# A change to a kernel

A Trainium2 kernel in raw Bass. Each change is traced through the code before it is run; then its result is given, and at the end why.

## The inputs

From the reference program:

~~~python
kernel_name = 'mk_gnn_ffn_d1_gnn_r8_7a2eb6'
~~~

The reference program's inputs, by name, type and shape:

~~~text
x: float32 [1250, 1024]
src: int32 [40000]
dst: int32 [40000]
L0_gnn_W_self0: float32 [1024, 1024]
L0_gnn_W_neigh0: float32 [1024, 1024]
L0_gnn_b0: float32 [1024]
L0_gnn_W_self1: float32 [1024, 1024]
L0_gnn_W_neigh1: float32 [1024, 1024]
L0_gnn_b1: float32 [1024]
L0_ffn_rw1: float32 [1024, 1024]
L0_ffn_rb1: float32 [1024]
L0_ffn_rw2: float32 [1024, 8]
L0_ffn_rb2: float32 [8]
L0_ffn_ew1: float32 [8, 1024, 256]
L0_ffn_eb1: float32 [8, 256]
L0_ffn_ew2: float32 [8, 256, 1024]
L0_ffn_eb2: float32 [8, 1024]
~~~

## The kernel

This version passes the check below. Parts that the changes do not touch are left out, as marked.

~~~python
from contextlib import ExitStack
import concourse.bass as bass
from concourse import mybir
F32 = mybir.dt.float32
F32R = mybir.dt.float32r
BF16 = mybir.dt.bfloat16
F16 = mybir.dt.float16
I32 = mybir.dt.int32
U16 = mybir.dt.uint16
ALU = mybir.AluOpType
ACT = mybir.ActivationFunctionType
AX = mybir.AxisListType
ds = bass.ds
N = 1250
D = 1024
P = 125
NT = N // P
KT = D // 128
E = 40000
NCH = E // P
G = 4
W = 25
NW = N // W
KW = NT * W
SPAN = 1024
# ... lines 26 to 31 stand in the diff
HID = 256
TOP = 2
M = 256
# ... lines 35 to 41 stand in the diff
    deepest = max(lag for lag, _ in stages)
    loops = (n - deepest - 1) // 2
    def plain(t):
        for lag, part in stages:
            if 0 <= t - lag < n:
# ... lines 47 to 49 left out
    with e.Fori(0, loops) as r:
# ... lines 51 to 58 left out
def build(nc, I, out):
    ctx = ExitStack()
    with ctx:
        prog = {k: [] for k in ("sync", "scalar", "vector", "gpsimd", "tensor")}
        def on(engine):
            return prog[engine].append
        def sem(name):
            return ctx.enter_context(nc.semaphore(name))
        top = nc.sbuf_base + (-nc.sbuf_base) % 32
        R_H, R_A, R_ACC, R_SLAB, R_WORK = (top + x for x in (0, 80000, 130016, 155040, 179616))
        R_CONST = R_WORK + 25344
        class Region:
            def __init__(self, at):
                self.at = at
# ... lines 73 to 79 left out
        C = Region(R_CONST)
        ident = C("ident", [128, 128], F32)
        ones = C("ones", [128, 128], F32)
        bias = C("bias", [128, 3, KT], F32)
        ones_r = C("ones_r", [P, 128], F32R)
        rw2 = C("rw2", [128, KT, NX], F32)
        mv = C("mv", [P, 2, 2], F32)
        stats = C("stats", [P, 2, 2, 6], F32)
        rstd = C("rstd", [P, 2, 4], F32)
        epst = C("epst", [128, 1], F32)
        logit = C("logit", [P, NT, NX], F32)
        flagi = C("flagi", [1, 8], I32)
        H = Region(R_H)
        h_hi = H("h_hi", [128, KT, N], F32R)
        h_lo = H("h_lo", [128, KT, N], F32R)
        adj = Region(R_A)("adj", [P, NT, N], F32R)
        adj_f = adj[:].bitcast(F32)
        S = Region(R_WORK)
        src_hot = S("src_hot", [P, 2, G, P], BF16)
        key_hot = S("key_hot", [P, 2, G, KW], BF16)
        seq_i = S("seq_i", [P, KW], I32)
        seq16 = S("seq16", [P, KW], F16)
        dcol = S("dcol", [P, NCH], F32)
        scol = S("scol", [P, NCH + G], F32)
        key = S("key", [P, NCH + G], F32)
# ... lines 105 to 107 left out
        junk = S("junk", [P, NCH], F32)
        src_now = S("src_now", [P, 2, G], F32)
        key_now = S("key_now", [P, 2, G], F32)
        counted = S("counted", [P, 2, KW], F32)
# ... lines 112 to 115 left out
        window = S("window", [P, FAST], F32)
# ... lines 117 to 119 left out
        col = S("col", [P, 16], F32)
        assert S.at <= R_CONST
        S = Region(R_ACC + 16384)
# ... lines 123 to 126 left out
        S = Region(R_CONST + 3072)
        tabj = S("tabj", [1, FAST], I32)
        tabc = S("tabc", [1, FAST], I32)
        L = Region(R_ACC)
        xn = L("xn", [P, 2, D], F32)
        xin = L("xin", [P, 2, D], F32)
        L = Region(R_SLAB)
        w_raw = L("w_raw", [128, 2, KT, 128], F32)
        w_hi = L("w_hi", [128, 2, KT, 128], F32R)
        w_lo = L("w_lo", [128, 2, KT, 128], F32R)
        L = Region(R_WORK)
        yT = L("yT", [128, N], F32)
        self_part = L("self_part", [128, N], F32)
        dinv_row = L("dinv_row", [128, N], F32)
        y_hi = L("y_hi", [P, NT, 128], F32R)
        y_lo = L("y_lo", [P, NT, 128], F32R)
        L = Region(R_ACC)
# ... lines 144 to 150 stand in the diff
        rb2b = S("rb2b", [P, NX], F32)
        eb1c = S("eb1c", [128, NX * HK], F32)
        ids_i = S("ids_i", [128, NS * SUB], I32)
        id_now = S("id_now", [128, 2, SUB], I32)
        slot_now = S("slot_now", [P, 2, TOP], I32)
# ... lines 156 to 159 left out
        S = Region(R_WORK)
        before = S("before", [P, P], F32)
# ... lines 162 to 174 left out
        first = S("first", [P, NX], F32)
# ... lines 176 to 181 left out
        S = Region(R_H)
# ... lines 183 to 194 left out
        gate_T = S("gate_T", [NX, N], F32)
        eb2 = S("eb2", [NX, D], F32)
        assert S.at <= R_WORK
        S = Region(R_WORK)
        o_rows = S("o_rows", [128, 2, SUB, D], F32)
        assert S.at <= R_CONST
        S = Region(R_H)
        pick = S("pick", [P, 2, TOP, D], F32)
        r_rows = S("r_rows", [P, 2, D], F32)
# ... lines 204 to 210 stand in the diff
        s_id = sem("s_id")
        s_rb2 = sem("s_rb2")
        s_ones = sem("s_ones")
        s_none = sem("s_none")
        s_small = [sem(f"s_small{i}") for i in range(6)]
        def wait_apart(e, sem, value):
            e.wait_ge(sem, value)
            e.sem_inc(s_none, 1)
        @on("gpsimd")
        def _(e):
            e.memset(ident[:], 0.0).then_inc(s_id, 1)
# ... lines 222 to 227 left out
        def _(e):
            e.dma_start(s_rows[:], I["src"].rearrange("(t p n) -> p t n", p=80, n=P)).then_inc(s_small[1], 16)
            for b, name in enumerate(("L0_gnn_b0", "L0_gnn_b1", "L0_ffn_rb1")):
                e.dma_start(bias[:, b, :], I[name].rearrange("(k p) -> p k", p=128),
                            allow_slow_non_contiguous=True).then_inc(s_small[3 + b], 16)
# ... lines 233 to 237 left out
        s_etp = sem("s_etp")
# ... lines 239 to 241 left out
        def _(e):
            e.dma_start(d_rows[:], I["dst"].rearrange("(t p n) -> p t n", p=80, n=P)).then_inc(s_small[0], 16)
            e.dma_start(d_seq[:], I["dst"].rearrange("(p n) -> p n", p=P)).then_inc(s_seq, 16)
            e.wait_ge(s_dn, 1)
            e.dma_start(d_next[0:P - 1, :], I["dst"][1:1 + (P - 1) * NCH].rearrange("(p n) -> p n", p=P - 1)).then_inc(s_next, 16)
            e.dma_start(d_next[P - 1:P, 0:NCH - 1], I["dst"][1 + (P - 1) * NCH:E].rearrange("(p n) -> p n", p=1)).then_inc(s_next, 16)
# ... lines 248 to 263 left out
        def _(e):
# ... lines 265 to 269 left out
            def link(ins):
                n[0] += 1
                ins.then_inc(s_tb, 1)
                e.wait_ge(s_tb, n[0])
# ... lines 274 to 302 left out
            e.wait_ge(s_etp, 4)
            link(e.tensor_copy(first_, ps[0:NW, 4, 0:1]))
            link(e.scalar_tensor_tensor(out=o, in0=first_, scalar=-float(G), in1=c0, op0=ALU.mult, op1=ALU.add))
            e.sem_inc(s_ecast, 1)
            e.wait_ge(s_etp, 5)
            link(e.tensor_copy(dd, ps[0:NW, 4, 8:9]))
            link(e.tensor_scalar(past[:], step_n[0:NW, :], first_, None, ALU.is_ge))
            link(e.tensor_scalar(past_d[:], past[:], dd, None, ALU.mult))
            e.sem_inc(s_ecast, 1)
            e.wait_ge(s_next, 32)
            e.wait_ge(s_seq, 16)
            link(e.tensor_tensor(junk[:], d_seq[:], d_next[:], ALU.is_gt))
            link(e.tensor_reduce(col[:, 8:9], junk[:], AX.X, ALU.add))
            e.sem_inc(s_ecast, 1)
# ... lines 317 to 327 stand in the diff
        @on("tensor")
        def _(e):
            e.wait_ge(s_id, 2)
            e.wait_ge(s_ones, 1)
            def turn(i, rows):
                e.wait_ge(s_ecast, i + 1)
                for t in range(4):
                    mm = e.transpose(ps[0:P, i, 80 * t:80 * t + 80], rows[:, t, :], ident[0:80, 0:80])
                mm.then_inc(s_etp, 1)
            turn(0, d_rowf)
            e.wait_ge(s_tb, 1)
            for bank, row in ((2, 0), (3, P - 1)):
                mm = e.matmul(ps[0:NW, bank, 0:NCH], ident[0:P, row:row + 1].to_broadcast([P, NW]), dcol[:],
# ... lines 341 to 354 left out
        def split_slab(e, u, loaded, value, done):
            wait_apart(e, loaded, value)
            e.tensor_copy(w_hi[:, u, :, :], w_raw[:, u, :, :]).then_inc(done, 1)
        def rest_slab(e, u, done, value):
            e.wait_ge(done, value)
            e.tensor_tensor(w_lo[:, u, :, :], w_raw[:, u, :, :], w_hi[:, u, :, :].bitcast(F32), ALU.subtract).then_inc(done, 1)
        def product(e, bank, u, wait, full):
            for c, (a, w) in enumerate(COLS):
                wait(c)
                passes = ((w_hi, h_hi), (w_hi, h_lo), (w_lo, h_hi))
                n = 0
                for k in range(KT):
                    for wt, ht in passes:
                        n += 1
                        mm = e.matmul(ps[:, bank + c, 0:w], wt[:, u, k, :], ht[:, k, a:a + w],
# ... lines 370 to 376 stand in the diff
            w_ok = [sem(f"{tag}_wok{u}") for u in range(2)]
            @on("sync")
            def _(e):
                loadable(e)
                for u, w in enumerate((w_neigh, w_self)):
                    e.dma_start(w_raw[:, u, :, :], view(w)[:, :, 0:128]).then_inc(w_in[u], 16)
# ... lines 383 to 394 stand in the diff
            x_in = [sem(f"{tag}_in{u}") for u in range(2)]
            st = sem(f"{tag}_st")
            sq = sem(f"{tag}_sq")
            xr = sem(f"{tag}_xr")
            tp = sem(f"{tag}_tp")
            hi = sem(f"{tag}_hi")
            lo = sem(f"{tag}_lo")
# ... lines 402 to 404 left out
            def _(e):
                free(e)
                e.sem_inc(xr, 2)
                def load(i, u):
                    e.dma_start(rows(i, u), src[ds(i * P, P), :]).then_inc(x_in[u], 16)
                def store(i, u):
                    e.wait_ge(xr, i + 3)
                    e.dma_start(t_out[ds(i * P, P), :], xn[:, u, :]).then_inc(t_st[u], 16)
# ... lines 413 to 477 left out
            def _(e):
# ... lines 479 to 481 left out
                def head(i, u, q):
                    e.wait_ge(xr, i + 3)
                    for g in range(2):
# ... lines 485 to 488 left out
                        mm.then_inc(tp, 1)
                pipeline(e, NT, (0, head))
            if kept is not None:
                @on("gpsimd")
                def _(e):
                    def add(i, u, q):
                        e.wait_ge(xr, i + 3)
                        e.tensor_tensor(rows(i, u), rows(i, u), xn[:, u, :], ALU.add).then_inc(sm, 1)
                    pipeline(e, NT, (0, add))
            return dict(lo=(lo, 2 * NT + 4), t_st=t_st, sm=(sm, NT + 2))
        ln0 = layer_norm("ln0", I["x"], lambda e: None)
        s_az = sem("s_az")
        s_acc = sem("s_acc")
# ... lines 502 to 589 stand in the diff
        def sums(e, ones_, adj_):
            for c, (a, w) in enumerate(COLS):
                for k in range(NT):
                    mm = e.matmul(ps[:, 3 + c, 0:w], ones_, adj_[:, k, a:a + w], start=(k == 0), stop=(k == NT - 1))
                mm.then_inc(s_deg, 1)
# ... lines 595 to 600 stand in the diff
            with e.If(big):
                sums(e, ones[0:P, :], adj_f)
            with e.Else():
                e.sem_inc(s_deg, 3)
        @on("vector")
        def _(e):
            for c, (a, w) in enumerate(COLS):
                e.wait_ge(s_deg, c + 1)
                e.tensor_reduce(col[0:1, 10 + c:11 + c], ps[0:1, 3 + c, 0:w], AX.X, ALU.max).then_inc(s_big, 1)
            e.wait_ge(s_big, 3)
            e.tensor_reduce(col[0:1, 13:14], col[0:1, 10:13], AX.X, ALU.max).then_inc(s_big, 1)
            e.wait_ge(s_big, 4)
            e.tensor_scalar(col[0:1, 14:15], col[0:1, 13:14], EXACT, None, ALU.is_ge).then_inc(s_big, 1)
            e.wait_ge(s_big, 5)
# ... lines 615 to 624 stand in the diff
            agg_out = sem(f"{tag}_aggout")
            t_full = sem(f"{tag}_tfull")
            t_hi = sem(f"{tag}_thi")
            t_free = sem(f"{tag}_tfree")
            sp_free = sem(f"{tag}_spfree")
            u_done = sem(f"{tag}_udone")
# ... lines 631 to 637 stand in the diff
            def _(e):
                with e.Fori(1, KT) as m:
                    for u, w in enumerate((w_neigh, w_self)):
                        e.wait_ge(w_ok[u], 2 * m)
                        e.dma_start(w_raw[:, u, :, :], view(w)[:, :, ds(m * 128, 128)]).then_inc(w_in[u], 16)
            @on("gpsimd")
            def _(e):
                with e.Fori(1, KT) as m:
                    for u, full, n in ((0, x_full, 3 * m), (1, z_full, 6 * m - 3)):
                        e.wait_ge(full, n)
                        split_slab(e, u, w_in[u], 16 * m + 16, w_ok[u])
                        rest_slab(e, u, w_ok[u], 2 * m + 1)
# ... lines 650 to 656 stand in the diff
                def neigh(m):
                    e.wait_ge(w_ok[0], 2 * m + 2)
                    product(e, 0, 0, lambda c: e.wait_ge(x_free, 3 * m + c + 1), x_full)
                def own(m):
                    e.wait_ge(w_ok[1], 2 * m + 2)
                    product(e, 3, 1, lambda c: e.wait_ge(agg_out, 3 * m + c + 1), z_full)
                def turn(n0, source, partitions, width):
                    for g, (t, n) in enumerate(GROUPS):
                        e.wait_ge(t_free, n0 + g // 2)
                        for i in range(n):
# ... lines 667 to 717 stand in the diff
                        e.activation(yT[:, a:a + w], ps[:, c, 0:w], ACT.Copy).then_inc(x_free, 1)
                def own(m):
                    for c, (a, w) in enumerate(COLS):
                        e.wait_ge(z_full, 6 * m + c + 1)
                        wait_apart(e, sp_free, 3 * m + c + 1)
                        e.activation(self_part[:, a:a + w], ps[:, 3 + c, 0:w], ACT.Identity,
                                     bias=bias[:, b, ds(m, 1)]).then_inc(own_out, 1)
                def high(m):
                    for g, (t, n) in enumerate(GROUPS):
                        e.wait_ge(t_full, T * m + g + 1)
# ... lines 728 to 750 stand in the diff
                step(0, first=True)
# ... lines 752 to 759 stand in the diff
                def low(m):
                    for g, (t, n) in enumerate(GROUPS):
                        e.wait_ge(t_hi, 3 * m + g + 1)
# ... lines 763 to 770 stand in the diff
                        e.wait_ge(agg_out, 3 * m + c + 1 + 3)
                        e.tensor_tensor(layer_out[:, a:a + w], layer_out[:, a:a + w], self_part[:, a:a + w], ALU.add)\
                            .then_inc(u_done, 1)
                        e.wait_ge(u_done, 3 * m + c + 1)
                        e.sem_inc(sp_free, 1)
                def residual(m):
                    e.wait_ge(x_in, 16 * m + 16)
                    e.wait_ge(st, 16 * m + 16)
                    for g, (t, n) in enumerate(GROUPS):
                        e.wait_ge(t_full, T * m + 3 + g + 1)
                        e.tensor_tensor(x2_slab[:, t:t + n, :], ps[0:P, 6 + g % 2, 0:128 * n].rearrange("p (k n) -> p k n", k=n),
# ... lines 782 to 842 stand in the diff
        rw1_view = I["L0_ffn_rw1"].rearrange("(k p) n -> p k n", p=128)
        @on("sync")
        def _(e):
            e.dma_start(rw2[:], I["L0_ffn_rw2"].rearrange("(k p) n -> p k n", p=128)).then_inc(s_small[2], 16)
            for u in range(2):
                e.wait_ge(l1["w_ok"][u], 2 * KT)
                e.dma_start(w_raw[:, u, :, :], rw1_view[:, :, 128 * u:128 * u + 128]).then_inc(r_in[u], 16)
        @on("gpsimd")
        def _(e):
            e.wait_ge(l1["z_full"][0], 6 * (KT - 1) + 3)
            for u in range(2):
                split_slab(e, u, r_in[u], 16, r_ok)
                rest_slab(e, u, r_ok, 2 * u + 1)
        ln2 = layer_norm("ln2", x2_d, lambda e: e.wait_ge(l1["st"], 16 * KT + 16), t_d, x2_all)
# ... lines 857 to 862 left out
        def _(e):
            with e.Fori(1, KT // 2) as q:
                for u in range(2):
                    e.wait_ge(r_ok, 4 * q + 2 * u - 2)
                    e.dma_start(w_raw[:, u, :, :], rw1_view[:, :, ds(q * 256 + 128 * u, 128)]).then_inc(r_in[u], 16)
        @on("gpsimd")
        def _(e):
            with e.Fori(1, KT // 2) as q:
                for u in range(2):
                    e.wait_ge(r_full, 6 * q + 3 * u)
                    split_slab(e, u, r_in[u], 16 * q + 16, r_ok)
                    rest_slab(e, u, r_ok, 4 * q + 2 * u + 1)
# ... lines 875 to 908 left out
        def _(e):
            normed(e)
            e.memset(hidden[:, 0, :], 0.0).then_inc(r_zero, 1)
            e.wait_ge(r_log, KT + 2)
        b_st = sem("b_st")
        @on("sync")
        def _(e):
            e.wait_ge(*ln2["sm"])
            e.dma_start(r_d.rearrange("(t p) n -> p t n", p=P), x2_all[:]).then_inc(b_st, 16)
# ... lines 918 to 954 left out
            def link(ins):
                n[0] += 1
                ins.then_inc(g_v, 1)
                e.wait_ge(g_v, n[0])
# ... lines 959 to 1139 left out
        bank = lambda g: ps[:, g % 2, :].rearrange("p (k n) -> p k n", k=2)
# ... lines 1141 to 1152 left out
            def rows(s, u, q, groups=range(4)):
                for g in groups:
                    e.wait_ge(m_tx, 4 * s + g + 1 + 8)
                    e.activation(group(xt_hi, u, g), bank(g), ACT.Copy).then_inc(m_xhi, 1)
# ... lines 1157 to 1184 left out
            def rows(s, u, q, groups=range(4)):
                for g in groups:
                    e.wait_ge(m_xhi, 4 * s + g + 1)
                    e.tensor_tensor(group(xt_lo, u, g), bank(g), group(xt_hi, u, g).bitcast(F32), ALU.subtract).then_inc(m_xlo, 1)
# ... lines 1189 to 1275 left out
                def _(e, parts=parts):
                    for part in parts:
                        part(e)
# ... lines 1279 to 1295 left out
~~~

## The check

Each version is built for the chip and then run in the instruction-level simulator with its race detector on. The run must end, and the outputs must be finite and agree with the reference within bounds. A version can fail by a data race, a semaphore race, a deadlock, NaN or inf, wrong values, a read of memory that it has not written, or a refusal by the build. The simulator fills memory that was never written with NaN and refuses most reads of bytes that still belong to an earlier tile. The race detector takes semaphore waits and drains, with what follows from them, as order. Queue order serves between TensorE's matmuls and transposes, except in the row-tile case below; on another engine it does not order a compute instruction's write after an earlier compute instruction's read, whatever the distance. It also counts as data races, when nothing orders them, two engines on one PSUM bank and 32-partition quadrant, reads included; two matmuls from different row tiles of one tiling mode into one bank and quadrant; and two Pool instructions in which different Q7 cores both read or both write the same 16 partitions, the cores being counted from each operand's start partition. A wait on an engine's compute instruction covers its earlier compute instructions. Most reads of SBUF or PSUM bytes last written under another tensor's name are refused, padding included.

## Change 1, to the kernel above

~~~diff
--- before.py
+++ after.py
@@ -26,6 +26,8 @@
 EXACT = 4096.0
 FAST = NCH // G + NW
 ROUNDS = NCH // G
+SLOTS = 2 * KT
+LEAD = 2
 GROUPS = ((0, 4), (4, 4), (8, 2))
 COLS = ((0, 418), (418, 416), (834, 416))
 NX = 8
@@ -35,7 +37,6 @@
 NS = (TOP * N + NX * (M - 1)) // M
 SUB = M // 128
 HK = HID // 128
-H_IN = 4
 EPS = 1e-5
 ROUND = 1.5 * 2.0 ** 23
 def pipeline(e, n, *stages):
@@ -144,7 +145,11 @@
         layer_out = L("layer_out", [128, N], F32)
         x_slab = L("x_slab", [P, NT, 128], F32)
         x2_slab = L("x2_slab", [P, NT, 128], F32)
-        h_in = Region(R_ACC + 5024)("h_in", [128, H_IN, N], F32)
+        L = Region(R_ACC)
+        yT0 = L("yT0", [128, N], F32)
+        self0 = L("self0", [128, N], F32)
+        y_hi0 = L("y_hi0", [P, NT, 128], F32R)
+        y_lo0 = L("y_lo0", [P, NT, 128], F32R)
         x2_all = Region(R_A)("x2_all", [P, NT, D], F32)
         hidden = Region(R_ACC + 8192)("hidden", [128, 2, N], F32)
         S = Region(R_CONST + 3072)
@@ -204,7 +209,8 @@
         y_rows = S("y_rows", [P, 2, D], F32)
         ps = ctx.enter_context(nc.psum_tensor("ps", [128, 8, 512], F32))
         o_d = nc.dram_tensor("o_d", (NS * M, D), F32, kind="Internal").ap()
-        h1_d = nc.dram_tensor("h1_d", (KT, 128, N), F32, kind="Internal").ap()
+        y_d = nc.dram_tensor("y_d", (KT, 2, P, NT, 128), F32, kind="Internal").ap()
+        self_d = nc.dram_tensor("self_d", (KT, 128, N), F32, kind="Internal").ap()
         x2_d = nc.dram_tensor("x2_d", (N, D), F32, kind="Internal").ap()
         t_d = nc.dram_tensor("t_d", (N, D), F32, kind="Internal").ap()
         r_d = nc.dram_tensor("r_d", (N, D), F32, kind="Internal").ap()
@@ -317,11 +323,13 @@
             e.wait_ge(s_etp, 6)
             link(e.tensor_scalar(window[:], ps[0:P, 5, 0:FAST], -float(SPAN), float(SPAN), ALU.mult, ALU.add))
             link(e.tensor_scalar(tabj[:], ps[0:1, 5, 0:FAST], 1.0, None, ALU.subtract))
+            e.wait_ge(s_etp, 7)
+            link(e.tensor_scalar(col[0:1, 14:15], ps[0:1, 4, 16:17], 0.0, None, ALU.is_gt))
+            link(e.tensor_copy(flagi[:, 0:1], col[0:1, 14:15]))
+            link(e.tensor_scalar(col[0:1, 13:14], col[0:1, 14:15], float(NCH), None, ALU.mult))
             link(e.scalar_tensor_tensor(out=junk[0:1, 0:FAST], in0=step_n[0:1, :], scalar=float(G),
                                         in1=ps[0:1, 5, 256:256 + FAST], op0=ALU.mult, op1=ALU.add))
-            link(e.tensor_scalar(tabc[:], junk[0:1, 0:FAST], float(NCH), None, ALU.min))
-            e.wait_ge(s_etp, 7)
-            link(e.tensor_scalar(flagi[:, 0:1], ps[0:1, 4, 16:17], 0.0, None, ALU.is_equal))
+            link(e.tensor_scalar(tabc[:], junk[0:1, 0:FAST], col[0:1, 13:14], float(NCH), ALU.max, ALU.min))
             link(e.memset(col[:, 9:10], 0.0))
             link(e.memset(col[:, 15:16], -float(SPAN)))
             e.tensor_copy(ones_r[:], ones[0:P, :]).then_inc(s_tab, 1)
@@ -370,7 +378,7 @@
                                       start=(n == 1), stop=(n == 3 * KT))
                 mm.then_inc(full, 1)
         view = lambda w: w.rearrange("(k p) n -> p k n", p=128)
-        def first_slabs(tag, w_self, w_neigh, loadable, splittable):
+        def first_slabs(tag, w_self, w_neigh, loadable, splittable, split=2):
             x_full = sem(f"{tag}_xfull")
             z_full = sem(f"{tag}_zfull")
             w_in = [sem(f"{tag}_win{u}") for u in range(2)]
@@ -383,12 +391,12 @@
             @on("gpsimd")
             def _(e):
                 splittable(e)
-                for u in range(2):
+                for u in range(split):
                     split_slab(e, u, w_in[u], 16, w_ok[u])
                     rest_slab(e, u, w_ok[u], 1)
             return w_self, w_neigh, x_full, z_full, w_in, w_ok
         nothing = lambda e: None
-        slabs0 = first_slabs("l0", I["L0_gnn_W_self0"], I["L0_gnn_W_neigh0"], nothing, nothing)
+        slabs0 = first_slabs("l0", I["L0_gnn_W_self0"], I["L0_gnn_W_neigh0"], nothing, nothing, 1)
         def layer_norm(tag, src, free, t_out=None, kept=None):
             rows = (lambda i, u: kept[:, ds(i, 1), :].rearrange("p a n -> p (a n)")) if kept is not None else \
                 (lambda i, u: xin[:, u, :])
@@ -502,88 +510,205 @@
         @on("gpsimd")
         def _(e):
             e.memset(adj_f, 0.0).then_inc(s_az, 1)
-        now = sem("now")
-        hot = sem("hot")
-        prod = sem("prod")
-        out_ = sem("out_")
-        took = sem("took")
-        moved = sem("moved")
         class Counts:
-            def scalar(e, n, u, c, base):
-                wait_apart(e, hot, n + 1)
+            def __init__(self, tag):
+                self.now = sem(f"{tag}_now")
+                self.hot = sem(f"{tag}_hot")
+                self.prod = sem(f"{tag}_prod")
+                self.out = sem(f"{tag}_out")
+                self.took = sem(f"{tag}_took")
+            def start(self, e):
+                e.sem_inc(self.hot, 2)
+                e.sem_inc(self.prod, 2)
+                e.sem_inc(self.out, 1)
+                e.sem_inc(self.took, 2)
+            def place(self, e, n, u, c, base):
+                wait_apart(e, self.hot, n + 1)
                 e.activation(src_now[:, u, :], scol[:, ds(c, G)], ACT.Copy)
-                e.activation(key_now[:, u, :], key[:, ds(c, G)], ACT.Identity, bias=base).then_inc(now, 1)
-            def evict(e, n, u):
-                e.wait_ge(took, n + 1)
-                wait_apart(e, prod, n + 3)
-                e.activation(counted[:, u, :], ps[0:P, u, 0:KW], ACT.Copy).then_inc(out_, 1)
-            def vector(e, n, u):
-                e.wait_ge(now, n + 1)
-                e.wait_ge(prod, n + 1)
+                e.activation(key_now[:, u, :], key[:, ds(c, G)], ACT.Identity, bias=base).then_inc(self.now, 1)
+            def evict(self, e, n, u):
+                e.wait_ge(self.took, n + 1)
+                wait_apart(e, self.prod, n + 3)
+                e.activation(counted[:, u, :], ps[0:P, 6, 0:KW], ACT.Copy).then_inc(self.out, 1)
+            def rows(self, e, n, u):
+                e.wait_ge(self.now, n + 1)
+                e.wait_ge(self.prod, n + 1)
                 for g in range(G):
                     e.tensor_scalar(src_hot[:, u, g, :], seq16[:, 0:P], src_now[:, u, g:g + 1], None, ALU.is_equal)
                 for g in range(G):
                     ins = e.tensor_scalar(key_hot[:, u, g, :], seq16[:], key_now[:, u, g:g + 1], None, ALU.is_equal)
-                ins.then_inc(hot, 1)
-            def tensor(e, n, u):
-                e.wait_ge(hot, n + 3)
-                e.wait_ge(out_, n + 1)
+                ins.then_inc(self.hot, 1)
+            def multiply(self, e, n, u):
+                e.wait_ge(self.hot, n + 3)
+                e.wait_ge(self.out, n + 1)
                 for g in range(G):
-                    mm = e.matmul(ps[0:P, u, 0:KW], src_hot[:, u, g, :], key_hot[:, u, g, :], start=(g == 0), stop=(g == G - 1))
-                mm.then_inc(prod, 1)
-            def gpsimd(e, n, u, j):
-                e.wait_ge(out_, n + 3)
-                wait_apart(e, took, n + 2)
+                    mm = e.matmul(ps[0:P, 6, 0:KW], src_hot[:, u, g, :], key_hot[:, u, g, :], start=(g == 0), stop=(g == G - 1))
+                mm.then_inc(self.prod, 1)
+            def add(self, e, n, u, j):
+                e.wait_ge(self.out, n + 2)
+                wait_apart(e, self.took, n + 2)
                 cols = adj_f[:, :, ds(j * W, W)]
-                e.tensor_tensor(cols, counted[:, u, :].rearrange("p (t w) -> p t w", t=NT), cols, ALU.add).then_inc(took, 1)
+                e.tensor_tensor(cols, counted[:, u, :].rearrange("p (t w) -> p t w", t=NT), cols, ALU.add).then_inc(self.took, 1)
         def window_of(e, s):
             return e.value_load(tabj[0:1, ds(s, 1)], min_val=0, max_val=NW - 1)
         def chunk_of(e, s):
             return e.value_load(tabc[0:1, ds(s, 1)], min_val=0, max_val=NCH)
-        def fast(engine, e):
-            pipeline(e, FAST, *dict(
-                scalar=((0, lambda s, u, q: Counts.scalar(e, s, u, chunk_of(e, s), window[:, ds(s, 1)])),
-                        (2, lambda s, u, q: Counts.evict(e, s, u))),
-                vector=((0, lambda s, u, q: Counts.vector(e, s, u)),),
-                tensor=((0, lambda s, u, q: Counts.tensor(e, s, u)),),
-                gpsimd=((0, lambda s, u, q: Counts.gpsimd(e, s, u, window_of(e, s))),))[engine])
-        def full(engine, e):
-            base = col[:, 9:10]
-            with e.Fori(0, NW) as j:
-                n = j * ROUNDS
-                pipeline(e, ROUNDS, *dict(
-                    scalar=((0, lambda s, u, q: Counts.scalar(e, n + s, u, s * G, base)),
-                            (2, lambda s, u, q: Counts.evict(e, n + s, u))),
-                    vector=((0, lambda s, u, q: Counts.vector(e, n + s, u)),),
-                    tensor=((0, lambda s, u, q: Counts.tensor(e, n + s, u)),),
-                    gpsimd=((0, lambda s, u, q: Counts.gpsimd(e, n + s, u, j)),))[engine])
-                if engine == "scalar":
-                    wait_apart(e, now, n + ROUNDS)
-                    e.activation(base, base, ACT.Identity, bias=col[:, 15:16]).then_inc(moved, 1)
-                    e.wait_ge(moved, j + 1)
-        def both(engine):
+        moved = sem("moved")
+        any_order, by_order = Counts("any"), Counts("sorted")
+        def unsorted(engine):
             @on(engine)
             def _(e):
                 e.wait_ge(s_tab, 1)
                 e.wait_ge(s_az, 1)
                 if engine == "tensor":
-                    e.sem_inc(hot, 2)
-                    e.sem_inc(prod, 2)
-                    e.sem_inc(out_, 2)
-                    e.sem_inc(took, 2)
+                    any_order.start(e)
+                    by_order.start(e)
+                base = col[:, 9:10]
                 flag = e.value_load(flagi[0:1, 0:1], min_val=0, max_val=1)
                 with e.If(flag):
-                    fast(engine, e)
+                    with e.Fori(0, NW) as j:
+                        n = j * ROUNDS
+                        pipeline(e, ROUNDS, *dict(
+                            scalar=((0, lambda s, u, q: any_order.place(e, n + s, u, s * G, base)),
+                                    (2, lambda s, u, q: any_order.evict(e, n + s, u))),
+                            vector=((0, lambda s, u, q: any_order.rows(e, n + s, u)),),
+                            tensor=((0, lambda s, u, q: any_order.multiply(e, n + s, u)),),
+                            gpsimd=((0, lambda s, u, q: any_order.add(e, n + s, u, j)),))[engine])
+                        if engine == "scalar":
+                            wait_apart(e, any_order.now, n + ROUNDS)
+                            e.activation(base, base, ACT.Identity, bias=col[:, 15:16]).then_inc(moved, 1)
+                            e.wait_ge(moved, j + 1)
                     if engine == "gpsimd":
-                        e.wait_ge(took, FAST + 2)
+                        e.wait_ge(any_order.took, NW * ROUNDS + 2)
                 with e.Else():
-                    full(engine, e)
-                    if engine == "gpsimd":
-                        e.wait_ge(took, NW * ROUNDS + 2)
-                if engine == "gpsimd":
-                    e.sem_inc(s_acc, 1)
+                    e.sem_inc(s_none, 1)
         for engine in ("scalar", "vector", "gpsimd", "tensor"):
-            both(engine)
+            unsorted(engine)
+        assert FAST == SLOTS * KT + LEAD
+        _, _, x_full, z_full, w_in, w_ok = slabs0
+        x_free = sem("x_free")
+        own_out = sem("own_out")
+        t_full = sem("t_full")
+        t_hi = sem("t_hi")
+        t_free = sem("t_free")
+        y_st = sem("y_st")
+        TURNS = {9: 0, 12: 1, 15: 2}
+        def high_group(e, g, out):
+            t, n = GROUPS[g]
+            return out[:, t:t + n, :], ps[0:P, 7, 0:128 * n].rearrange("p (k n) -> p k n", k=n)
+        def tiles(e, body):
+            with e.Fori(0, KT - 1) as m:
+                body(m, False)
+            body(KT - 1, True)
+        @on("tensor")
+        def _(e):
+            e.wait_ge(*ln0["lo"])
+            e.sem_inc(x_free, 3)
+            e.sem_inc(own_out, 3)
+            e.sem_inc(z_full, 3)
+            e.sem_inc(t_free, 1)
+            def body(m, last):
+                for t in range(SLOTS):
+                    own, k = divmod(t, KT)
+                    if k == 0:
+                        e.wait_ge(w_ok[own], 2 * m + 2)
+                    for p, (wt, ht) in enumerate(((w_hi, h_hi), (w_hi, h_lo), (w_lo, h_hi))):
+                        for c, (a, w) in enumerate(COLS):
+                            if k == 0 and p == 0:
+                                e.wait_ge((x_free, own_out)[own], 3 * m + c + 1)
+                            mm = e.matmul(ps[:, 3 * own + c, 0:w], wt[:, own, k, :], ht[:, k, a:a + w],
+                                          start=(k == 0 and p == 0), stop=(k == KT - 1 and p == 2))
+                            if k == KT - 1 and p == 2:
+                                mm.then_inc((x_full, z_full)[own], 1)
+                    if t in TURNS:
+                        g = TURNS[t]
+                        e.wait_ge(x_free, 3 * m + 6)
+                        e.wait_ge(t_free, 3 * m + g + 1)
+                        i0, n = GROUPS[g]
+                        for i in range(n):
+                            mm = e.transpose(ps[0:P, 7, 128 * i:128 * i + 128], yT0[:, P * (i0 + i):P * (i0 + i + 1)], ident[:])
+                        mm.then_inc(t_full, 1)
+                    by_order.multiply(e, SLOTS * m + t, t % 2)
+            tiles(e, body)
+            for n in range(SLOTS * KT, FAST):
+                by_order.multiply(e, n, n % 2)
+        @on("scalar")
+        def _(e):
+            e.wait_ge(s_small[3], 16)
+            e.wait_ge(*ln0["lo"])
+            def place(s, u):
+                by_order.place(e, s, u, chunk_of(e, s), window[:, ds(s, 1)])
+            for s in range(LEAD):
+                place(s, s % 2)
+            def body(m, last):
+                for t in range(SLOTS):
+                    place(SLOTS * m + t + LEAD, t % 2)
+                    by_order.evict(e, SLOTS * m + t, t % 2)
+                    if t == KT - 1:
+                        for c, (a, w) in enumerate(COLS):
+                            e.wait_ge(x_full, 3 * m + c + 1)
+                            e.activation(yT0[:, a:a + w], ps[:, c, 0:w], ACT.Copy).then_inc(x_free, 1)
+                    if t in TURNS:
+                        if TURNS[t] == 0:
+                            e.wait_ge(y_st, 48 * m + 16)
+                        e.wait_ge(t_full, 3 * m + TURNS[t] + 1)
+                        to, bank = high_group(e, TURNS[t], y_hi0)
+                        e.activation(to, bank, ACT.Copy).then_inc(t_hi, 1)
+                    if t == SLOTS - 1:
+                        for c, (a, w) in enumerate(COLS):
+                            wait_apart(e, z_full, 3 * m + c + 1 + 3)
+                            e.activation(self0[:, a:a + w], ps[:, 3 + c, 0:w], ACT.Identity,
+                                         bias=bias[:, 0, ds(m, 1)]).then_inc(own_out, 1)
+            tiles(e, body)
+            for n in range(SLOTS * KT, FAST):
+                by_order.evict(e, n, n % 2)
+        @on("vector")
+        def _(e):
+            for s in range(LEAD):
+                by_order.rows(e, s, s % 2)
+            def body(m, last):
+                for t in range(SLOTS):
+                    by_order.rows(e, SLOTS * m + t + LEAD, t % 2)
+                    if t in TURNS:
+                        e.wait_ge(t_hi, 3 * m + TURNS[t] + 1)
+                        to, bank = high_group(e, TURNS[t], y_lo0)
+                        e.tensor_tensor(to, bank, high_group(e, TURNS[t], y_hi0)[0].bitcast(F32),
+                                        ALU.subtract).then_inc(t_free, 1)
+            tiles(e, body)
+        @on("gpsimd")
+        def _(e):
+            def body(m, last):
+                for t in range(SLOTS):
+                    s = SLOTS * m + t
+                    by_order.add(e, s, t % 2, window_of(e, s))
+                    if t == 1:
+                        e.wait_ge(z_full, 3 * m + 3)
+                        split_slab(e, 1, w_in[1], 16 * m + 16, w_ok[1])
+                    if t == 4:
+                        rest_slab(e, 1, w_ok[1], 2 * m + 1)
+                    if t == KT + 1 and not last:
+                        e.wait_ge(x_full, 3 * m + 3)
+                        split_slab(e, 0, w_in[0], 16 * m + 32, w_ok[0])
+                    if t == KT + 4 and not last:
+                        rest_slab(e, 0, w_ok[0], 2 * m + 3)
+            tiles(e, body)
+            for n in range(SLOTS * KT, FAST):
+                by_order.add(e, n, n % 2, window_of(e, n))
+            e.wait_ge(by_order.took, FAST + 2)
+            e.sem_inc(s_acc, 1)
+        @on("sync")
+        def _(e):
+            e.sem_inc(y_st, 16)
+            with e.Fori(1, KT) as m:
+                for u, w in enumerate((I["L0_gnn_W_neigh0"], I["L0_gnn_W_self0"])):
+                    e.wait_ge(w_ok[u], 2 * m)
+                    e.dma_start(w_raw[:, u, :, :], view(w)[:, :, ds(m * 128, 128)]).then_inc(w_in[u], 16)
+                e.wait_ge(t_free, 3 * m + 1)
+                for i, t in enumerate((y_hi0, y_lo0)):
+                    e.dma_start(y_d[ds(m - 1, 1), i].rearrange("a p t n -> p (a t) n"),
+                                t[:].bitcast(F32)).then_inc(y_st, 16)
+                e.wait_ge(own_out, 3 * m + 3)
+                e.dma_start(self_d[ds(m - 1, 1)].rearrange("a p n -> p (a n)"), self0[:]).then_inc(y_st, 16)
         s_deg = sem("s_deg")
         s_big = sem("s_big")
         s_drow = sem("s_drow")
@@ -595,6 +720,7 @@
         @on("tensor")
         def _(e):
             e.wait_ge(s_acc, 1)
+            e.wait_ge(own_out, 3 * KT + 3)
             sums(e, ones_r[:], adj)
             e.wait_ge(s_big, 6)
             big = e.value_load(flagi[0:1, 1:2], min_val=0, max_val=1)
@@ -615,10 +741,87 @@
             e.tensor_copy(flagi[:, 1:2], col[0:1, 14:15]).then_inc(s_big, 1)
             e.wait_ge(s_deg, 6)
             for c, (a, w) in enumerate(COLS):
-                e.tensor_scalar(self_part[:, a:a + w], ps[:, 3 + c, 0:w], 1.0, None, ALU.max).then_inc(s_drow, 1)
+                e.tensor_scalar(yT[:, a:a + w], ps[:, 3 + c, 0:w], 1.0, None, ALU.max).then_inc(s_drow, 1)
                 e.wait_ge(s_drow, 2 * c + 1)
-                e.reciprocal(dinv_row[:, a:a + w], self_part[:, a:a + w]).then_inc(s_drow, 1)
-        def layer(tag, slabs, b, last, free, h_ready, own_ready, meanwhile=None):
+                e.reciprocal(dinv_row[:, a:a + w], yT[:, a:a + w]).then_inc(s_drow, 1)
+        z2_full = sem("z2_full")
+        part_done = sem("part_done")
+        u_done = sem("u_done")
+        h_h = sem("h_h")
+        h_l = sem("h_l")
+        y_in = [sem(f"y_in{u}") for u in range(2)]
+        held = ((y_hi0, y_lo0, self0), (y_hi, y_lo, self_part))
+        h_row = lambda t, k: t[:, ds(k, 1), :].rearrange("p a n -> p (a n)")
+        def aggregate(e, banks, parts, big, ready, full):
+            def sums(parts, adj_):
+                for c, (a, w) in enumerate(COLS):
+                    ready(c)
+                    n = 0
+                    for k in range(NT):
+                        for y in parts:
+                            n += 1
+                            mm = e.matmul(ps[:, banks + c, 0:w], y[:, k, :], adj_[:, k, a:a + w],
+                                          start=(n == 1), stop=(n == 2 * NT))
+                    mm.then_inc(full, 1)
+            with e.If(big):
+                sums([y[:].bitcast(F32) for y in parts], adj_f)
+            with e.Else():
+                sums(parts, adj)
+        @on("sync")
+        def _(e):
+            e.wait_ge(s_acc, 1)
+            e.wait_ge(y_st, 48 * (KT - 1) + 16)
+            e.sem_inc(u_done, 3)
+            def load(i, u, q):
+                e.wait_ge(u_done, 3 * i + 3)
+                for t, d in zip(held[1 - u], (y_d[ds(i, 1), 0], y_d[ds(i, 1), 1], self_d[ds(i, 1)])):
+                    if t.dtype == F32R:
+                        e.dma_start(t[:].bitcast(F32), d.rearrange("a p t n -> p (a t) n")).then_inc(y_in[1 - u], 16)
+                    else:
+                        e.dma_start(t[:], d.rearrange("a p n -> p (a n)")).then_inc(y_in[1 - u], 16)
+            pipeline(e, KT - 1, (0, load))
+        @on("tensor")
+        def _(e):
+            big = e.value_load(flagi[0:1, 1:2], min_val=0, max_val=1)
+            e.wait_ge(t_free, 3 * KT + 1)
+            aggregate(e, 0, held[0][:2], big, lambda c: None, z2_full)
+            e.wait_ge(s_drow, 6)
+            def item(i, u, q):
+                e.wait_ge(y_in[1 - u], 48 * q + 48)
+                aggregate(e, 3 - 3 * u, held[1 - u][:2], big, lambda c: e.wait_ge(u_done, 3 * i + c + 1), z2_full)
+            pipeline(e, KT - 1, (0, item))
+        @on("vector")
+        def _(e):
+            def total(n, k, banks, self_):
+                for c, (a, w) in enumerate(COLS):
+                    e.wait_ge(z2_full, 3 * n + c + 1)
+                    e.tensor_tensor(layer_out[:, a:a + w], ps[:, banks + c, 0:w], dinv_row[:, a:a + w], ALU.mult).then_inc(part_done, 1)
+                    e.wait_ge(part_done, 3 * n + c + 1)
+                    e.tensor_tensor(layer_out[:, a:a + w], layer_out[:, a:a + w], self_[:, a:a + w], ALU.add)\
+                        .then_inc(u_done, 1)
+                e.wait_ge(h_h, n + 1)
+                e.scalar_tensor_tensor(out=h_row(h_lo, k), in0=layer_out[:], scalar=0.0, in1=h_row(h_hi, k).bitcast(F32),
+                                       op0=ALU.max, op1=ALU.subtract).then_inc(h_l, 1)
+            total(0, KT - 1, 0, self0)
+            def item(i, u, q):
+                e.wait_ge(y_in[1 - u], 48 * q + 48)
+                total(i + 1, i, 3 - 3 * u, held[1 - u][2])
+            pipeline(e, KT - 1, (0, item))
+        @on("scalar")
+        def _(e):
+            def relu(n, k):
+                wait_apart(e, u_done, 3 * n + 6)
+                e.activation(h_row(h_hi, k), layer_out[:], ACT.Relu).then_inc(h_h, 1)
+            relu(0, KT - 1)
+            pipeline(e, KT - 1, (0, lambda i, u, q: relu(i + 1, i)))
+        def l0_products(e):
+            e.wait_ge(x_full, 3 * KT)
+            e.wait_ge(z_full, 3 * KT + 3)
+        def l0_split(e):
+            for u in range(2):
+                e.wait_ge(w_ok[u], 2 * KT)
+        slabs1 = first_slabs("l1", I["L0_gnn_W_self1"], I["L0_gnn_W_neigh1"], l0_split, l0_products)
+        def layer(tag, slabs, b, free):
             w_self, w_neigh, x_full, z_full, w_in, w_ok = slabs
             x_free = sem(f"{tag}_xfree")
             own_out = sem(f"{tag}_ownout")
@@ -631,7 +834,7 @@
             x_in = sem(f"{tag}_xin")
             st = sem(f"{tag}_st")
             x2_ok = sem(f"{tag}_x2ok")
-            T = 6 if last else 3
+            T = 6
             nat = lambda a: a.rearrange("(t p) n -> p t n", p=P)
             x_view, x2_view = nat(I["x"]), nat(x2_d)
             @on("sync")
@@ -650,7 +853,6 @@
             @on("tensor")
             def _(e):
                 free(e)
-                h_ready(e)
                 big = e.value_load(flagi[0:1, 1:2], min_val=0, max_val=1)
                 e.sem_inc(x_free, 3)
                 e.sem_inc(agg_out, 3)
@@ -667,51 +869,33 @@
                             mm = e.transpose(ps[0:P, 6 + g % 2, 128 * i:128 * i + 128],
                                              source[:, P * (t + i):P * (t + i + 1)], ident[:])
                         mm.then_inc(t_full, 1)
-                def sums(m, parts, adj_):
-                    for c, (a, w) in enumerate(COLS):
-                        e.wait_ge(own_out, 3 * m + c + 1)
-                        n = 0
-                        for k in range(NT):
-                            for y in parts:
-                                n += 1
-                                mm = e.matmul(ps[:, 3 + c, 0:w], y[:, k, :], adj_[:, k, a:a + w],
-                                              start=(n == 1), stop=(n == 2 * NT))
-                        mm.then_inc(z_full, 1)
-                def aggregate(m):
+                def aggregated(m):
                     e.wait_ge(t_free, T * m + 3)
-                    with e.If(big):
-                        sums(m, (y_hi[:].bitcast(F32), y_lo[:].bitcast(F32)), adj_f)
-                    with e.Else():
-                        sums(m, (y_hi, y_lo), adj)
+                    aggregate(e, 3, (y_hi, y_lo), big, lambda c: e.wait_ge(own_out, 3 * m + c + 1), z_full)
                 def back(m):
                     e.wait_ge(u_done, 3 * m + 3)
                     turn(T * m + 3, layer_out, 128, P)
                 def step(m, first=False, final=False):
-                    if first:
-                        own_ready(e)
                     own(m)
-                    if last and not first:
+                    if not first:
                         back(m - 1)
                     e.wait_ge(x_free, 3 * m + 6)
                     turn(T * m, yT, 128, P)
                     if not final:
                         neigh(m + 1)
-                    aggregate(m)
+                    aggregated(m)
                 neigh(0)
                 step(0, first=True)
                 with e.Fori(1, KT - 1) as m:
                     step(m)
                 step(KT - 1, final=True)
-                if last:
-                    back(KT - 1)
+                back(KT - 1)
             @on("scalar")
             def _(e):
                 e.wait_ge(s_small[3 + b], 16)
                 free(e)
-                own_ready(e)
                 e.sem_inc(sp_free, 3)
-                if last:
-                    e.sem_inc(st, 16)
+                e.sem_inc(st, 16)
                 def neigh(m):
                     for c, (a, w) in enumerate(COLS):
                         e.wait_ge(x_full, 3 * m + c + 1)
@@ -728,23 +912,16 @@
                         e.activation(y_hi[:, t:t + n, :], ps[0:P, 6 + g % 2, 0:128 * n].rearrange("p (k n) -> p k n", k=n),
                                      ACT.Copy).then_inc(t_hi, 1)
                 def store(m):
-                    if not last:
-                        e.wait_ge(u_done, 3 * m + 3)
-                        e.dma_start(h1_d[ds(m, 1), :, :].rearrange("a p n -> p (a n)"), layer_out[:]).then_inc(st, 16)
-                    else:
-                        e.wait_ge(x2_ok, 3 * m + 3)
-                        e.dma_start(x2_view[:, :, ds(m * 128, 128)], x2_slab[:]).then_inc(st, 16)
+                    e.wait_ge(x2_ok, 3 * m + 3)
+                    e.dma_start(x2_view[:, :, ds(m * 128, 128)], x2_slab[:]).then_inc(st, 16)
                 def fetch(m):
-                    if last:
-                        e.dma_start(x_slab[:], x_view[:, :, ds(m * 128, 128)]).then_inc(x_in, 16)
+                    e.dma_start(x_slab[:], x_view[:, :, ds(m * 128, 128)]).then_inc(x_in, 16)
                 def step(m, first=False, final=False):
                     own(m)
-                    if not last and not first:
-                        store(m - 1)
                     high(m)
                     if not final:
                         neigh(m + 1)
-                    if last and not first:
+                    if not first:
                         store(m - 1)
                     fetch(m)
                 neigh(0)
@@ -752,8 +929,7 @@
                 with e.Fori(1, KT - 1) as m:
                     step(m)
                 step(KT - 1, final=True)
-                if last:
-                    store(KT - 1)
+                store(KT - 1)
             @on("vector")
             def _(e):
                 free(e)
@@ -763,8 +939,6 @@
                         e.tensor_tensor(y_lo[:, t:t + n, :], ps[0:P, 6 + g % 2, 0:128 * n].rearrange("p (k n) -> p k n", k=n),
                                         y_hi[:, t:t + n, :].bitcast(F32), ALU.subtract).then_inc(t_free, 1)
                 def total(m):
-                    if not last:
-                        e.wait_ge(st, 16 * m)
                     for c, (a, w) in enumerate(COLS):
                         e.wait_ge(z_full, 6 * m + 3 + c + 1)
                         e.tensor_tensor(layer_out[:, a:a + w], ps[:, 3 + c, 0:w], dinv_row[:, a:a + w], ALU.mult).then_inc(agg_out, 1)
@@ -782,61 +956,19 @@
                                         x_slab[:, t:t + n, :], ALU.add).then_inc(x2_ok, 1)
                         e.wait_ge(x2_ok, 3 * m + g + 1)
                         e.sem_inc(t_free, 1)
-                def step(m, first=False, final=False):
-                    if last and not first:
+                def step(m, first=False):
+                    if not first:
                         residual(m - 1)
                     low(m)
-                    if final and meanwhile:
-                        meanwhile(e)
                     total(m)
                 step(0, first=True)
-                with e.Fori(1, KT - 1) as m:
+                with e.Fori(1, KT) as m:
                     step(m)
-                step(KT - 1, final=True)
-                if last:
-                    residual(KT - 1)
+                residual(KT - 1)
             return dict(st=st, z_full=(z_full, 6 * KT), w_ok=w_ok, u_done=u_done)
-        def turned(e):
-            e.wait_ge(ln0["lo"][0], ln0["lo"][1])
-            e.wait_ge(s_acc, 1)
-        h_got = [sem(f"h_got{u}") for u in range(H_IN)]
-        h_h = sem("h_h")
-        h_l = sem("h_l")
-        h_row = lambda t, k: t[:, ds(k, 1), :].rearrange("p a n -> p (a n)")
-        def relu_low(e, k, source):
-            e.wait_ge(h_h, k + 1)
-            e.scalar_tensor_tensor(out=h_row(h_lo, k), in0=source, scalar=0.0, in1=h_row(h_hi, k).bitcast(F32),
-                                   op0=ALU.max, op1=ALU.subtract).then_inc(h_l, 1)
-        l0 = layer("l0", slabs0, 0, False, turned, nothing, lambda e: e.wait_ge(s_drow, 6),
-                   lambda e: [relu_low(e, k, h_in[:, k % H_IN, :]) for k in range(KT - 1)])
-        def l0_products(e):
-            e.wait_ge(l0["z_full"][0], 6 * (KT - 1) + 3)
-        def l0_split(e):
-            for u in range(2):
-                e.wait_ge(l0["w_ok"][u], 2 * KT)
-        slabs1 = first_slabs("l1", I["L0_gnn_W_self1"], I["L0_gnn_W_neigh1"], l0_split, l0_products)
-        @on("sync")
-        def _(e):
-            for k in range(KT - 1):
-                e.wait_ge(l0["st"], 16 * k + 16)
-                if k >= H_IN:
-                    e.wait_ge(h_l, k - H_IN + 1)
-                e.dma_start(h_in[:, k % H_IN, :], h1_d[k]).then_inc(h_got[k % H_IN], 16)
-        @on("scalar")
-        def _(e):
-            l0_products(e)
-            for k in range(KT - 1):
-                e.wait_ge(h_got[k % H_IN], 16 * (k // H_IN) + 16)
-                e.activation(h_row(h_hi, k), h_in[:, k % H_IN, :], ACT.Relu).then_inc(h_h, 1)
-            e.wait_ge(l0["u_done"], 3 * KT)
-            e.activation(h_row(h_hi, KT - 1), layer_out[:], ACT.Relu).then_inc(h_h, 1)
-        @on("vector")
-        def _(e):
-            relu_low(e, KT - 1, layer_out[:])
         def relued(e):
             e.wait_ge(h_l, KT)
-        l1 = layer("l1", slabs1, 1, True, lambda e: (e.wait_ge(*l0["z_full"]), e.wait_ge(l0["st"], 16 * (KT - 1))),
-                   relued, nothing)
+        l1 = layer("l1", slabs1, 1, relued)
         r_in = [sem(f"r_in{u}") for u in range(2)]
         r_ok = sem("r_ok")
         r_full = sem("r_full")
~~~

### Trace

1. Hunks in order.
- Constants: `SLOTS = 16`, `LEAD = 2`; `H_IN` goes.
- Tiles: `h_in` goes. `yT0`, `self0`, `y_hi0`, `y_lo0` arrive at `R_ACC`.
- DRAM: `h1_d` becomes `y_d` and `self_d`.
- Tables: `flagi[0]` is inverted, and `tabc` takes its bounds from `col[0:1, 13:14]`.
- `first_slabs` gains `split`.
- `Counts` becomes a class; its PSUM use moves to bank 6.
- The ordered count is interleaved with layer 0's products: banks 0-5, turns in bank 7, semaphores `x_free`, `own_out`, `t_full`, `t_hi`, `t_free`, `y_st`.
- The degree step writes `yT` instead of `self_part`.
- A new aggregation phase uses `z2_full`, `part_done`, `u_done`, `h_h`, `h_l`, `y_in`.
- `layer` now serves layer 1 only.

2. Space. In `Region(R_ACC)`, rounded to 32 bytes: 5024 + 5024 + 5120 + 5120 = 20288, against 25024 up to `R_SLAB`. `xn` and `xin` lie beneath, and the new work waits on `ln0["lo"]`. `FAST` = 80 + 50 = 130 = 16*8 + 2, so the assertion holds.

3. Do the count semaphores work with one PSUM bank? `out` starts at 1. `multiply(n)` waits for `n + 1`, which is evict n-1. `evict(n)` waits `took` n+1, which is add n-2 (start 2), so `counted[u]` is free. `add(n)` waits `out` n+2, its own evict. `rows(n)` waits `prod` n+1, which is multiply n-2. For n = 0, 9 and 129 these agree. Bank 6 has one user at a time.

4. Can the interleaving deadlock? At t = 7 Tensor posts `x_full` before `multiply(7)`. Scalar does `place(9)`, `evict(7)`, then copies to `yT0` and posts `x_free`. At t = 9 Tensor waits `x_free` 3m+6 (start 3), met by those copies, and `t_free` 3m+1, met at m = 0 by the start of 1. Vector at t = 9 needs `prod` 12, given by `multiply(9)`, which follows the transposes without waiting for Vector. Pool at t = 1 needs `z_full` 3m+3 and `w_in[1]` 16m+16; at t = 9, `w_in[0]` 16m+32, loaded by sync's trip m+1 after `w_ok[0]` 2m+2. At m = 7 that part is skipped. No cycle appears.

5. Reuse inside the tile loop. `y_hi0` at tile m waits `y_st` 48m+16, which covers the three stores of tile m-1, `self0` included. `y_lo0` follows through `t_hi`. `yT0` is rewritten after `x_full` of the next tile, posted behind the transposes on Tensor. Bank 7 is guarded by `t_full`, `t_hi`, `t_free`. These hold.

6. Aggregation, banks. `aggregate(e, 0, held[0][:2]...)` follows `t_free` 25 and reads the last tile, still on chip. Item 0 uses banks 3-5 after `s_drow` 6; item 1 uses banks 0-2 after `u_done` 4, 5, 6, posted once `total(0)` has read each bank. `load(1)` into `held[0]` waits `u_done` 6, so Tensor has finished with `y_hi0`. Sound.

7. Is `layer_out` safe between one `total` and the next? Vector ends `total(n)` with `e.scalar_tensor_tensor(out=h_row(h_lo, k), in0=layer_out[:], ...).then_inc(h_l, 1)`. It then waits `y_in`, then `z2_full` 3(n+1)+c+1, and writes `layer_out[:, a:a + w]` with `tensor_tensor`. The writer needs an order after that read.
- `z2_full` comes from Tensor, whose item waits `y_in` and `u_done` 3i+c+1.
- `y_in` comes from a load that waited `u_done` 3i+3.
- `u_done` is posted by the adds, which precede the `scalar_tensor_tensor`.
- Scalar's `h_h` precedes it too.

The only wait on `h_l` printed is `relued`, after all eight. So at n = 0 the read of `layer_out` by Vector and the write of columns 0-417 at n = 1 have only queue order between them. The check does not accept that for a write after a read on Vector. The same recurs for n = 1 to 6.

8. Is `R_WORK` free when sync's first load arrives? `load(0)` writes `y_hi`, `y_lo`, `self_part` after `s_acc`, `y_st` 352 and its own `sem_inc(u_done, 3)`. `s_acc` closes the count's buffers. But `col` is also in that region, and Vector uses `col[0:1, 10:15]` in the degree step, which begins after `s_acc`. Its offset: 2016 + 4000 + 1024 + 512 + 1280 + 1312 + 1312 for `src_hot` to `key`, 1280 + 32 + 32 + 2016 for `junk` to `counted`, 544 for `window`, in all at least 15360 before the left-out tiles. `y_hi` starts at 15072 and `y_lo` ends at 25312. With the left-out tiles `col` most likely falls inside one of them, though its exact place is not printed. Sync never waits on `s_big` or `s_drow`, although the move of the degree scratch to `yT` keeps `self_part` clear of this load. That is a second unordered pair, DMA against Vector on partition 0.

9. Other operands. `tabc` uses a `[1, 1]` fp32 pointer scalar beside an immediate, which is legal. The flag logic is consistent: unsorted input sets column 13 to 320, so every ordered chunk becomes 320, past the real edges, and adds nothing if the padding is as before; the padding's setup is left out. Layer 1 starts after `h_l` 8, so its own use of `layer_out` and `yT` is ordered.

10. Weighing. The tile loop counts out, so no hang is expected. The aggregation phase leaves `layer_out` read and rewritten on Vector without a wait, on every schedule. The first load also probably crosses `col` while the degree step works in it, perhaps even earlier; a stale-name read might surface from that, but the detector's report is the likelier first failure. The forecast is a data race.

Verdict before the run: it fails with a data race (chance of passing: 6 in 100).

### Result

The version failed with a data race.

~~~text
RaceCondition: Single-core race (core 0)
WRITE(col_85) without proper synchronization with prior op WRITE(y_lo_101) that updates y_in1 to 32, but this WRITE only waited on y_in1 >= 0. The prior op is SDMA packets on HWDGE queue of SP (qSPDynamicHW) engines 0,1,2,3,4 (#52 on engine 0).
Prior Instruction I-267 :  SP DMACopy out=[dt.float32@y_lo_101_set:[[1280, 125], [1, 1280]], R64[SP_bcreg0_lo:SP_bcreg0_hi]] in=[dt.float32@y_d_set:R[SP_tmp_265][[1280, 125], [1, 1280]], R64[SP_bcreg0_lo:SP_bcreg0_hi]] queue=qSPDynamicHW mode=Copy oob_is_err=True cce_op=AluOpType.bypass single_packet=False ant_dge_precooked=True  update:S[y_in1]+=16
Current Instruction I-3361 : DVE TensorReduce wait:S[s_deg]>=1 out=[dt.float32@col_85_set+10:[[16, 1], [1, 1]]] in=[dt.float32@ps_set+1536:[[4096, 1], [1, 418]]] op=AluOpType.max axis=AxisListType.X  update:S[s_big]++1
~~~

## Trying a fix

Step 8: I-267, `load(0)` into `y_lo`, raises `y_in1` to 32; I-3361, the first degree reduction into `col`, waits only `s_deg`. Vector must release that load after `s_drow` 6, which `dinv_row` also needs. Step 7's `layer_out` needs `h_l` waits.

~~~diff
--- before.py
+++ after.py
@@ -772,5 +772,4 @@
             e.wait_ge(s_acc, 1)
             e.wait_ge(y_st, 48 * (KT - 1) + 16)
-            e.sem_inc(u_done, 3)
             def load(i, u, q):
                 e.wait_ge(u_done, 3 * i + 3)
@@ -794,4 +793,5 @@
         def _(e):
             def total(n, k, banks, self_):
+                e.wait_ge(h_l, n)
                 for c, (a, w) in enumerate(COLS):
                     e.wait_ge(z2_full, 3 * n + c + 1)
@@ -803,4 +803,6 @@
                 e.scalar_tensor_tensor(out=h_row(h_lo, k), in0=layer_out[:], scalar=0.0, in1=h_row(h_hi, k).bitcast(F32),
                                        op0=ALU.max, op1=ALU.subtract).then_inc(h_l, 1)
+            e.wait_ge(s_drow, 6)
+            e.sem_inc(u_done, 3)
             total(0, KT - 1, 0, self0)
             def item(i, u, q):
~~~

`load(0)` still waits `u_done` 3, now posted by Vector after `s_drow` 6, so every use of `col` precedes it. All `u_done` increments now come from Vector in order, and counts stay unchanged. `h_l` n orders each read of `layer_out` before its rewrite; at n = 0 it passes at once. Tensor finishes the degree sums without needing this release, so no cycle appears. A fault hidden in the later aggregation or layer 1 remains the main risk. Chance of passing: 83 in 100.

The patched version passed the check.

The run passed, so the reported pair is closed; no chip ran the patched version. The patch cures the fault. It gives up the overlap of the first load with the degree step, and `s_drow` 6 comes later than the last printed use of `col`. The try's "every use of `col` precedes it" is shown only for the printed lines; uses in left-out lines cannot be checked here.

"which `dinv_row` also needs" is false: waits on `s_drow` 3 and 5 and on `part_done` 1 already order those reads. Nor is it true that Vector "must" release the load after `s_drow` 6: a wait on `s_big` 6 in sync, posted by the copy that makes the last printed read of `col`, would order it as well (not run). The `h_l` wait was not tested alone.

## Why change 1 failed

The deciding rule comes from the check: a DMA's write and an engine's write to the same bytes need an order between them, from waits or drains and what follows from them. Before the change `y_lo` was written by Vector's own `low`, which stood behind the degree step and its waits on `s_big` and `s_drow`. The change put a DMA in that writer's place, released by a count that sync raised itself.

A second rule applies to `layer_out`: on Vector, queue order does not order a write after an earlier read, so a wait that covers the read, or an explicit drain, must stand before the write.

A chip could be harmed by the first pair too. The Trainium skill's SBUF page gives DMA and engines separate ports, and nothing in the failing code orders the two. A `col` write that lands after the load corrupts `y_lo`, and a load that lands between the `col` writes and their reads can spoil the `EXACT` flag (not run).

The trace in hindsight. The forecast was right, but it put a different pair first. Step 8 decided it: `y_lo` ends at 25312 and `col` starts at 15360 or later. Its "most likely falls inside" rested on left-out tiles; the message settles it as `y_lo`. Step 10 names the `layer_out` pair first and the `col` pair only as probable, though it allows that the latter comes "perhaps even earlier". It does: the degree step stands before `total(0)` in Vector's program.

Three slips decided nothing. In step 1, `Counts` was already a class, and column 13 gives `tabc` only its lower bound. In step 4, `multiply(9)` does wait for Vector: it needs `hot` 12, which `rows(9)` posts at Vector's earlier t = 7, so no cycle follows.

Recounted, step 7 holds: before the write of columns 0-417 at n+1, no wait reaches the `scalar_tensor_tensor` of n, for n = 0 to 6. No run reported it. The patched version closes it with `e.wait_ge(h_l, n)` at the head of `total`.

To carry over. When a change adds a DMA that refills tiles overlaying an older scratch region, list every access to that scratch, small statistics columns included, and find the wait or chain of waits that orders it against the first load.
